# A change to a kernel

A Trainium2 kernel in raw Bass. Each change is traced through the code before it is run; then its result is given, and at the end why.

## The inputs

The reference program's inputs, by name, type and shape:

~~~text
x: float32 [8, 512, 256]
ctx_1024: float32 [8, 1601, 256]
L0_attn_past_kv: float32 [16, 16, 16]
L0_attn_W_qkv: float32 [256, 768]
L0_attn_gn_weight: float32 [16]
L0_attn_gn_bias: float32 [16]
L0_xattn_Wq: float32 [256, 256]
L0_xattn_bq: float32 [256]
L0_xattn_Wk: float32 [256, 256]
L0_xattn_bk: float32 [256]
L0_xattn_Wv: float32 [256, 256]
L0_xattn_bv: float32 [256]
L0_xattn_Wo: float32 [256, 256]
L0_xattn_bo: float32 [256]
L0_ffn_gate_w: float32 [8, 256]
L0_ffn_lb_bias: float32 [8]
L0_ffn_expert_gate_w: float32 [8, 128, 256]
L0_ffn_expert_up_w: float32 [8, 128, 256]
L0_ffn_expert_down_w: float32 [8, 256, 128]
L0_ffn_shared_gate_w: float32 [256, 256]
L0_ffn_shared_up_w: float32 [256, 256]
L0_ffn_shared_down_w: float32 [256, 256]
~~~

## The kernel

This version passes the check below. Parts that the changes do not touch are left out, as marked.

~~~python
from contextlib import ExitStack
import numpy as np
import concourse.bass as bass
from concourse import mybir
F32 = mybir.dt.float32
BF16 = mybir.dt.bfloat16
F32R = mybir.dt.float32r
ALU = mybir.AluOpType
ACT = mybir.ActivationFunctionType
AX = mybir.AxisListType
P = 128
B, T, D, H = 8, 512, 256, 16
HD = D // H
TT = T // P
KT = D // P
HT = P // HD
NT = B * TT
S = 1601
SC = -(-S // P)
EPS = 1e-5
def widths(total, step):
    return [min(step, total - i) for i in range(0, total, step)]
R_BANKS = 6
SPLIT_PASSES = ((1, 0), (0, 1), (0, 0))
Y_BANKS = (7, 6)
HPAIR = 2
R_BY_ACT = ("q", "k", "out")
def r_items(b):
    def score(c):
        return [("score", b, c, i) for i in range(TT)]
    def state(c):
        return [("state", b, c, f) for f in range(KT)]
# ... lines 33 to 46 stand in the diff
    with ExitStack() as ctx:
        def sb(name, shape, dt=F32):
            return ctx.enter_context(nc.sbuf_tensor(name, shape, dt))
        def sem(name):
            return ctx.enter_context(nc.semaphore(name))
        ps = ctx.enter_context(nc.psum_tensor("r_ps", [P, 8, 512], F32))
        ident = sb("r_ident", [P, P])
        decay = sb("r_decay", [P, H, P])
        qdecay = sb("r_qdecay", [P, KT, P])
        kscale = sb("r_kscale", [P, D])
# ... lines 57 to 62 left out
        past = sb("r_past", [P, KT, HD])
# ... lines 64 to 66 left out
        xn = sb("r_xn", [P, TT, D])
        xnT = [sb(f"r_xnT{part}", [P, KT, T], F32R) for part in ("_rounded", "_rest")]
# ... lines 69 to 72 left out
        kd = sb("r_kd", [P, TT, D])
        vz = sb("r_vz", [P, TT, H // 2, 4, HD])
        probs = sb("r_probs", [P, 2, H, P])
        state = sb("r_state", [P, TT, KT, P])
        stmp = sb("r_stmp", [P, KT, P])
        rT = sb("r_rT", [P, TT, KT, P])
        bst = sb("r_bst", [P, TT, 6])
        lmv = sb("r_lmv", [P, TT, 2])
        rbst = sb("r_rbst", [P, TT, 6])
# ... lines 82 to 87 stand in the diff
        std = sb("r_std", [P, TT])
        rstd = sb("r_rstd", [P, TT])
        ga = sb("r_ga", [P, KT])
        gbm = sb("r_gbm", [P, KT])
        y = sb("r_y", [P, KT, T])
        x_loaded, consts = sem("x_loaded"), sem("r_consts")
        filled, drained_v, drained_a = sem("r_filled"), sem("r_drained_v"), sem("r_drained_a")
# ... lines 95 to 100 stand in the diff
        x1_ready, vz_zero = sem("x1_ready"), sem("vz_zero")
        ident_loaded = sem("ident_loaded")
        rw_loaded, rw_rounded, rw_split = sem("rw_loaded"), sem("rw_rounded"), sem("rw_split")
        link_r = sem("r_link")
        NCONST = 10
        def wait_drained(engine, item):
            n = R_AT[item]
            engine.wait_ge(drained_a if item[0] in R_BY_ACT else drained_v, R_NTH[n])
        def read(engine, *item):
            engine.wait_ge(filled, R_AT[item] + 1)
            return ps[:, R_AT[item] % R_BANKS, :]
        block = ctx.enter_context(nc.Block())
        @block.sync
        def _(sp):
            sp.dma_start(x_all[:, 0:TT, :], io["x"][0].rearrange("(n p) d -> p n d", p=P)).then_inc(x_loaded, 16)
            sp.dma_start(ident[:], io["ident"]).then_inc(ident_loaded, 16)
            sp.dma_start(wqkv[:], io["wqkv"].rearrange("(k p) n -> p k n", p=P)).then_inc(rw_loaded, 16)
            for t, name in ((kscale, "kscale"), (qdecay, "qdecay"), (headmask, "headmask"),
# ... lines 119 to 121 left out
            for b in range(1, B):
                sp.wait_ge(x_loaded, 16 * b)
                sp.dma_start(x_all[:, b * TT:(b + 1) * TT, :],
                             io["x"][b].rearrange("(n p) d -> p n d", p=P)).then_inc(x_loaded, 16)
            cross_inputs.load(sp, io)
        @block.tensor
        def _(pe):
            def v_of(c, f):
                return vz[:, c, f * HT // 2:(f + 1) * HT // 2, 0:4:3, :]
# ... lines 131 to 137 stand in the diff
                if b:
                    pe.wait_ge(x1_ready, b * 2)
                for half in range(2):
                    for t in range(2):
                        for f in range(KT):
                            m = pe.transpose(ps[:, Y_BANKS[half], t * D + f * P:t * D + (f + 1) * P],
                                             y[:, f, (2 * half + t) * P:(2 * half + t + 1) * P], ident[:])
                    m.then_inc(y_filled, 1)
            def stats(b):
                pe.wait_ge(stats_ready, b + 1)
                pe.matmul(ps[:, R_BANKS, 0:2], meanw[:], rs2[:], start=True, stop=True).then_inc(stats_filled, 1)
            def turn_rows(b):
                pe.wait_ge(xn_ready, b + 1)
                for f in range(KT):
                    o = bank("xnT", b, f)
                    for t in range(TT):
                        m = pe.transpose(ps[:, o, t * P:(t + 1) * P], xn[:, t, f * P:(f + 1) * P], ident[:])
# ... lines 155 to 161 left out
            def project(kind, b):
                wait_drained(pe, ("xnT", b, KT - 1))
                part = 0 if kind == "q" else 1
                for f in range(KT):
                    product(ps[:, bank(kind, b, f), :],
                            lambda l, kk: w_parts[l][:, kk, part * D + f * P:part * D + (f + 1) * P],
                            lambda r, kk: xnT[r][:, kk, :]).then_inc(filled, 1)
            def values(b, c):
                o = bank("v", b, c)
                product(ps[:, o, D:2 * D], lambda l, kk: xnT[l][:, kk, c * P:(c + 1) * P],
# ... lines 172 to 177 left out
            def scores(b, c):
                banks = [bank("score", b, c, i) for i in range(TT)]
                for f in range(KT):
                    if c == 0:
                        pe.wait_ge(q_wide, b * KT * HPAIR + (f + 1) * HPAIR)
                    for i, o in enumerate(banks):
                        rows = slice(32 * i, 32 * (i + 1))
                        m = pe.matmul(ps[:, o, f * HPAIR * P:(f + 1) * HPAIR * P], kT[b % 2][rows, f, c * P:(c + 1) * P],
                                      qwide[b % 2][rows, f, :, c * P:(c + 1) * P], start=True, stop=True)
                        if f == KT - 1:
                            m.then_inc(filled, 1)
# ... lines 189 to 194 stand in the diff
            def output(b, c):
                wait_drained(pe, ("state", b, c - 1, KT - 1) if c else ("score", b, 0, TT - 1))
                if c == 1:
                    pe.wait_ge(q_decayed, b + 1)
                o = bank("out", b, c)
                for f in range(KT):
                    pe.matmul(ps[:, o, f * P:(f + 1) * P], past_bd[:, f, :], qT[b % 2][:, f, c * P:(c + 1) * P],
                              start=f == 0, stop=False, skip_group_check=True)
                    if c:
                        pe.matmul(ps[:, o, f * P:(f + 1) * P], state[:, c, f, :], qg[:, f, c * P:(c + 1) * P],
                                  start=False, stop=False, skip_group_check=True)
                for f in range(KT):
                    for odd in range(2):
                        for pair in range(HT // 2):
                            h = f * HT + 2 * pair + odd
                            m = pe.matmul(ps[32 * pair:32 * (pair + 1), o, f * P:(f + 1) * P],
                                          vz[:, c, h // 2, 2 * odd:2 * odd + 2, :].rearrange("p x d -> p (x d)"),
                                          probs[:, c % 2, h, :], start=False,
                                          stop=f == KT - 1 and odd == 1 and pair == HT // 2 - 1,
                                          tile_position=(0, 32 * pair), skip_group_check=True)
                m.then_inc(filled, 1)
            def batch(b):
                for c in range(TT):
                    values(b, c)
# ... lines 219 to 227 stand in the diff
                    turn_y(b - 1)
                scores(b, 2)
                if b < B - 1:
                    project("q", b + 1)
                states(b, 1)
                output(b, 1)
                scores(b, 3)
# ... lines 235 to 246 left out
            for b in range(B):
                batch(b)
            stats(B - 1)
            turn_y(B - 1)
        @block.scalar
        def _(act):
            def root(kind, b):
                act.wait_ge(var_ready, root_no(kind, b))
                nc.scalar.activation(std[:], var[:], ACT.Sqrt).then_inc(std_ready, 1)
            def widen(b, f):
                wait_drained(act, ("q", b, f))
# ... lines 258 to 263 stand in the diff
            def keep_q(b):
                for f in range(KT):
                    nc.scalar.activation(qT[b % 2][:, f, :], read(act, "q", b, f), ACT.Copy).then_inc(drained_a, 1)
                    widen(b, f)
            def keep_k(b):
                for f in range(KT):
                    nc.scalar.activation(kT[b % 2][:, f, :], read(act, "k", b, f), ACT.Copy).then_inc(drained_a, 1)
            def keep_out(b, c):
                nc.scalar.activation(rT[:, c].rearrange("p f t -> p (f t)"), read(act, "out", b, c)[:, 0:D],
# ... lines 273 to 281 stand in the diff
                    act.wait_ge(y_ready, b * KT)
                keep_out(b, 0)
                if b < B - 1:
                    keep_q(b + 1)
                if b:
                    root("second", b - 1)
                keep_out(b, 1)
# ... lines 289 to 302 stand in the diff
            root("second", B - 1)
        @block.gpsimd
        def _(pool):
            nc.gpsimd.memset(vz[:], 0.0).then_inc(vz_zero, 1)
            cross_inputs.preset(nc.gpsimd)
            pool.wait_ge(rw_rounded, 1)
            nc.gpsimd.tensor_tensor(w_parts[1][:], wqkv[:], w_parts[0][:], ALU.subtract).then_inc(rw_split, 1)
            pool.wait_ge(consts, 16 * NCONST)
            def decay_q(b):
# ... lines 312 to 315 left out
                nc.gpsimd.tensor_tensor(qg[:].rearrange("p k (c t) -> p k c t", c=TT),
                                        qT[b % 2][:].rearrange("p k (c t) -> p k c t", c=TT), qd,
                                        ALU.mult).then_inc(q_decayed, 1)
            def group_norm(b):
                pool.wait_ge(affine_ready, b + 1)
                nc.gpsimd.tensor_tensor(pool_carrier[:], ga[:], gbm[:], ALU.add)
                for f in range(KT):
                    nc.gpsimd.tensor_scalar(y[:, f, :].rearrange("p (c t) -> p c t", c=TT), rT[:, :, f, :], ga[:, f:f + 1], gbm[:, f:f + 1],
                                            ALU.mult, ALU.add).then_inc(y_ready, 1)
# ... lines 325 to 330 left out
        def _(dve):
            steps = [0]
            def link(ins):
                steps[0] += 1
                ins.then_inc(link_r, 1)
                dve.wait_ge(link_r, steps[0])
            def carry_wait():
                nc.vector.memset(carrier[:], 0.0)
            def row_moments(b):
                for t in range(TT):
                    ins = nc.vector.bn_stats(bst[:, t, :], x_all[:, b * TT + t, :])
                link(ins)
                carry_wait()
                for t in range(TT):
                    ins = nc.vector.bn_aggr(lmv[:, t, :], bst[:, t, :])
                link(ins)
# ... lines 347 to 360 stand in the diff
                    xb = x_all[:, b * TT + 2 * half:b * TT + 2 * half + 2, :]
                    nc.vector.tensor_tensor(xb, xb, ps[:, Y_BANKS[half], :].rearrange("p (t d) -> p t d", t=2),
                                            ALU.add).then_inc(x1_ready, 1)
                dve.wait_ge(x1_ready, b * 2 + 2)
                carry_wait()
                row_moments(b)
            def keep_second(b):
                out = ln2[:, b * TT:(b + 1) * TT, :]
                nc.vector.tensor_copy(out[:, :, 0], lmv[:, :, 0])
                dve.wait_ge(std_ready, root_no("second", b))
                link(nc.vector.reciprocal(out[:, :, 1], std[:]))
            def batch_moments(b):
                dve.wait_ge(chunk_stats, (b + 1) * TT)
                carry_wait()
                link(nc.vector.bn_aggr(rmv[:], rbst[:]))
                nc.vector.tensor_copy(rs2[:, 0:1], rmv[:, 0:1])
                nc.vector.scalar_tensor_tensor(out=rs2[:, 1:2], in0=rmv[:, 0:1], scalar=rmv[:, 0:1],
                                               in1=rmv[:, 1:2], op0=ALU.mult, op1=ALU.add).then_inc(stats_ready, 1)
            def batch_variance(b):
                dve.wait_ge(stats_filled, b + 1)
                link(nc.vector.tensor_copy(gs2[:], ps[:, R_BANKS, 0:2]))
                link(nc.vector.tensor_scalar(rmv[:, 0:1], gs2[:, 0:1], gs2[:, 0:1], None, ALU.mult))
                link(nc.vector.tensor_scalar(rmv[:, 1:2], gs2[:, 1:2], rmv[:, 0:1], EPS, ALU.subtract, ALU.add))
                nc.vector.tensor_copy(var[:], rmv[:, 1:2].broadcast_to([P, TT])).then_inc(var_ready, 1)
            def batch_affine(b):
                dve.wait_ge(std_ready, root_no("batch", b))
                link(nc.vector.reciprocal(rstd[:], std[:]))
                link(nc.vector.tensor_scalar(ga[:], gw[:], rstd[:, 0:1], None, ALU.mult))
                link(nc.vector.tensor_scalar(gbm[:], ga[:], gs2[:, 0:1], None, ALU.mult))
                nc.vector.tensor_tensor(gbm[:], gb[:], gbm[:], ALU.subtract).then_inc(affine_ready, 1)
            def keep_xnT(b):
                for f in range(KT):
                    o = read(dve, "xnT", b, f)
                    dve.wait_ge(rounded, b * KT + f + 1)
# ... lines 395 to 403 stand in the diff
                for i in range(TT):
                    o = read(dve, "score", b, c, i)
                    nc.vector.tensor_tensor(heads(probs[:, c % 2], i), o.rearrange("p (f t) -> p f t", f=KT),
                                            heads(decay, i), ALU.mult).then_inc(drained_v, 1)
            def states(b, c):
                for f in range(KT):
                    o = read(dve, "state", b, c, f)
                    if c == 0:
                        nc.vector.tensor_tensor(state[:, 1, f, :], o[:, 0:P], blockmask[:], ALU.mult).then_inc(drained_v, 1)
                    else:
                        wait_drained(dve, ("state", b, c - 1, f))
                        link(nc.vector.tensor_tensor(stmp[:, f, :], o[:, 0:P], blockmask[:], ALU.mult))
                        nc.vector.scalar_tensor_tensor(out=state[:, c + 1, f, :], in0=state[:, c, f, :],
                                                       scalar=chunkdecay[:, f:f + 1], in1=stmp[:, f, :],
                                                       op0=ALU.mult, op1=ALU.add).then_inc(drained_v, 1)
            def output(b, c):
                wait_drained(dve, ("out", b, c))
                nc.vector.bn_stats(rbst[:, c, :], rT[:, c].rearrange("p f t -> p (f t)")).then_inc(chunk_stats, 1)
# ... lines 422 to 433 stand in the diff
                values(b, 3)
# ... lines 435 to 443 stand in the diff
                if b:
                    second_moments(b - 1)
                states(b, 1)
                output(b, 1)
                if b:
# ... lines 449 to 458 stand in the diff
            mask_h = blockmask[:].rearrange("p (h e) -> p h e", h=HT).unsqueeze(1).broadcast_to([P, KT, HT, HD])
            for f in range(KT):
                ins = nc.vector.scalar_tensor_tensor(out=past_bd[:, f, :].rearrange("p (h e) -> p h e", h=HT),
# ... lines 462 to 468 stand in the diff
            batch_variance(B - 1)
            batch_affine(B - 1)
            second_moments(B - 1)
            keep_second(B - 1)
G = 4
GH = H // G
# ... lines 475 to 477 left out
XR = NB * HD
# ... lines 479 to 481 left out
FULL = S // 512
# ... lines 483 to 489 left out
NQ, NK = len(Q_COLS), len(K_COLS)
# ... lines 491 to 495 left out
BY_ACT = ("xnT", "q", "k", "v", "shift", "oT")
# ... lines 497 to 508 left out
def pieces_of(prev, following):
# ... lines 510 to 514 left out
    if prev:
        spread(0, (NORM_CHUNK, 4, 5, 7, 8), [("norm", G - 1), ("oT", 0), ("oT", 1), ("wo", 0), ("wo", 1)])
    for g in range(1, G):
        at[g][NORM_CHUNK].append(("norm", g - 1))
# ... lines 519 to 521 left out
    if following:
        q, k, v = q_pieces(), [k_pieces(f) for f in range(KT)], v_pieces()
        spread(0, (6, 9, 11, 12), [v[0], ("xnT", 0), ("xnT", 1), q[0]])
# ... lines 525 to 528 left out
def work_of(prev, following):
    first = [[[] for _ in range(SC)] for _ in range(G)]
    second = [[[] for _ in range(SC)] for _ in range(G)]
    early = 2 * 2 * AHEAD
    for g in range(G):
        if g < G - 1 or following:
# ... lines 535 to 537 left out
            for c in range(SC - AHEAD):
                n = 2 * -(-len(todo) // (2 * (SC - AHEAD - c)))
                first[g][c] += todo[0:2]
                second[g][c] += todo[2:n]
                todo = todo[n:]
            assert not todo
        if g < G - 2 or following:
            todo = maxima_items((g + 2) % G)[:early]
            for c in range(SC - AHEAD, SC):
                first[g][c] += todo[0:2]
                second[g][c] += todo[2:4]
                todo = todo[4:]
    pieces = pieces_of(prev, following)
    return [[(first[g][c], pieces[g][c], second[g][c]) for c in range(SC)] for g in range(G)]
def order(plan):
    return [item for group in plan for chunk in group for part in chunk for item in part]
def prologue_items():
    out = k_pieces(0) + [("xnT", f) for f in range(KT)] + q_pieces() + v_pieces()
# ... lines 556 to 562 left out
PLANS = [work_of(b > 0, b < B - 1) for b in range(B)]
PROLOGUE = prologue_items()
END = [("norm", G - 1), ("oT", 0), ("oT", 1), ("wo", 0), ("wo", 1)]
# ... lines 566 to 577 left out
def split_no(b, kind, f, i):
    if b == 0:
        ahead = {"q": NK + f * NQ, "k": f * (NK + KT * NQ)}
    else:
        ahead = {"q": f * NQ, "k": KT * NQ + f * NK}
    return b * SPLITS + ahead[kind] + i
class Stats:
    def __init__(self, nc, ctx):
        self.bst = ctx.enter_context(nc.sbuf_tensor("f_bst", [P, NT, 6], F32))
        self.mv = ctx.enter_context(nc.sbuf_tensor("f_mv", [P, NT, 2], F32))
        self.rows = (B - 1) * TT
class CrossInputs:
    def __init__(self, nc, ctx):
        def sb(name, shape):
            return ctx.enter_context(nc.sbuf_tensor(name, shape, F32))
        def sem(name):
            return ctx.enter_context(nc.semaphore(name))
# ... lines 595 to 599 left out
        self.vst = [sb(f"x_vst{g}", [P, SC, GH, HD + 1]) for g in range(G)]
# ... lines 601 to 619 left out
def cross_attention(nc, x_all, ln2, io, given, stats):
    with ExitStack() as ctx:
        def sb(name, shape, dt=F32):
            return ctx.enter_context(nc.sbuf_tensor(name, shape, dt))
        def sem(name):
            return ctx.enter_context(nc.semaphore(name))
# ... lines 626 to 642 left out
        xn, xnT = o_all, oT
# ... lines 644 to 651 left out
        filled, drained_v, drained_a = sem("w_filled"), sem("w_drained_v"), sem("w_drained_a")
        s_filled, exp_done, pv_used = sem("s_filled"), sem("exp_done"), sem("pv_used")
        pv_evac = sem("pv_evac")
        xn_ready, m_loaded = sem("x_xn_ready"), sem("m_loaded")
# ... lines 656 to 663 left out
        def split(engine, ops, dst, n, count, w):
            engine.wait_ge(drained_a, count)
            whole = rest[:, n % WHOLE, 0:w]
            ops.tensor_tensor(dst(0), whole, zero[:].broadcast_to([P, w]), ALU.add).then_inc(split_step, 1)
            engine.wait_ge(split_step, n + 1)
            ops.tensor_tensor(dst(1), whole, dst(0), ALU.subtract).then_inc(split_done, 1)
# ... lines 670 to 684 left out
        def _(sp):
# ... lines 686 to 692 left out
            def load_group(b, g, which="qk"):
                f, lo = g // 2, (g % 2) * GH * HD
# ... lines 695 to 699 left out
                for name, dst, src, parts in (("q", qst[g], q_dram, QPARTS), ("k", kst[g], k_dram, KPARTS)):
                    for half in range(2 if name in which else 0):
                        for n, part in enumerate(parts):
                            at = half * ROWS + n * HD
                            rows = src[b, f, part, lo:lo + GH * HD, :].rearrange("(j h d) c -> h d j c", h=2, d=HD)
                            sp.dma_start(dst[at:at + HD, :, :].bitcast(F32), rows[half]).then_inc(kq_loaded[g], 16)
# ... lines 706 to 750 left out
        def _(pe):
# ... lines 752 to 756 left out
            def fill(b, n, g=0):
                item = STREAM[n]
                kind = item[0]
                if n >= W_BANKS:
                    pe.wait_ge(drained_a if STREAM[n - W_BANKS][0] in BY_ACT else drained_v, NTH[n - W_BANKS])
                o = ps[:, WORK + n % W_BANKS, :]
                if kind == "xnT":
                    pe.wait_ge(xn_ready, b + 2)
                    for t in range(TT):
                        m = pe.transpose(o[:, t * P:(t + 1) * P], xn[:, t, item[1] * P:(item[1] + 1) * P], ident[:])
                elif kind == "q":
                    _, f, i = item
                    pe.wait_ge(drained_a, done(b, ("xnT", 1)))
                    c, w = Q_COLS[i]
                    for kk in range(KT):
                        m = pe.matmul(o[:, 0:w], wq[:, kk, f * P:(f + 1) * P], xnT[:, kk, c:c + w],
# ... lines 773 to 803 left out
                elif kind == "shift":
                    pe.wait_ge(drained_v, done(b, ("tails", item[1], PAIRS - 1, 1)))
# ... lines 806 to 809 left out
                elif kind == "norm":
# ... lines 811 to 813 left out
                elif kind == "oT":
                    pe.wait_ge(drained_v, done(b, ("norm", G - 1)))
# ... lines 816 to 826 left out
            def values(b, g, q):
# ... lines 828 to 836 left out
                for j in range(GH):
                    slot = (GH * x + issued(j)) % (2 * GH)
                    m = pe.matmul(ps[32 * j:32 * j + HD + 1, PV, :], vst[g][0:w, q, j, :],
# ... lines 840 to 843 left out
            def scores(b, g, c, pair):
                w = min(P, S - c * P)
                for h in (1, 0):
                    n = GH * (b * CHUNKS + g * SC + c) + issued(2 * pair + h)
                    if n >= S_BANKS:
                        pe.wait_ge(exp_done, n - S_BANKS + 1)
                    rows = slice(h * ROWS, h * ROWS + XR + MR)
                    pe.matmul(ps[0:w, n % S_BANKS, :], kst[g][rows, pair, c * P:c * P + w],
                              qst[g][rows, pair, :], start=True, stop=True).then_inc(s_filled, 1)
            def woven(b, g, c, pair, n, some):
                ahead = len(some) - 1 if some and all(item[0] == "max" for item in some) else 0
                for i in range(ahead):
                    fill(b, n + i, g)
                scores(b, g, c, pair)
                for i in range(ahead, len(some)):
# ... lines 859 to 864 left out
            for b in range(B):
                for g in range(G):
                    pe.wait_ge(m_loaded, MLOADS * (b * G + g + 1))
                    for c in range(SC):
                        first, pieces, second = PLANS[b][g][c]
# ... lines 870 to 872 left out
                        n = woven(b, g, c, 1, n + len(pieces), second)
# ... lines 874 to 882 left out
        def _(act):
            def drain(b, n, g=0):
# ... lines 885 to 893 left out
                elif kind == "v":
# ... lines 895 to 899 left out
                    nc.scalar.activation(v_all[0:w, c, :], o[0:w, 0:D], ACT.Copy).then_inc(drained_a, 1)
                elif kind == "xnT":
                    if b > 0:
                        act.wait_ge(drained_v, done(b, ("wo", 1)))
                    act.wait_ge(filled, n + 1)
                    nc.scalar.activation(xnT[:, item[1], :], o, ACT.Copy).then_inc(drained_a, 1)
                elif kind == "oT":
                    act.wait_ge(filled, n + 1)
                    nc.scalar.activation(oT[:, item[1], :], o, ACT.Copy).then_inc(drained_a, 1)
                elif kind == "shift":
# ... lines 910 to 912 left out
                    nc.scalar.activation(mrows[:], o[0:GH * MR, :], ACT.Copy).then_inc(drained_a, 1)
            def keep_whole(o, bias, i, w, n):
# ... lines 915 to 917 left out
                nc.scalar.activation(rest[:, i % WHOLE, 0:w], o[:, 0:w], ACT.Identity, bias=bias).then_inc(drained_a, 1)
            def evacuate(group):
                act.wait_ge(pv_used, group * SC)
                nc.scalar.activation(ou[:], ps[:, PV, :], ACT.Copy).then_inc(pv_evac, 1)
# ... lines 922 to 926 left out
            for b in range(B):
                for g in range(G):
                    for c in range(SC):
                        w = min(P, S - c * P)
                        for pair in range(2):
                            x = b * CHUNKS + g * SC + c
                            for s in range(GH * x + 2 * pair, GH * x + 2 * pair + 2):
# ... lines 934 to 936 left out
                                nc.scalar.activation(probs[0:w, s % (2 * GH), :], ps[0:w, s % S_BANKS, :],
                                                     ACT.Exp, scale=HD ** -0.5).then_inc(exp_done, 1)
                            if c == 1 and pair == 0 and (b or g):
                                if b and g == 0:
                                    act.wait_ge(drained_v, done(b - 1, ("norm", G - 2)))
                                elif b and g == 1:
                                    act.wait_ge(drained_v, done(b, ("norm", G - 1)))
                                elif g >= 2:
                                    act.wait_ge(drained_v, done(b, ("norm", g - 2)))
# ... lines 946 to 950 left out
            act.wait_ge(drained_v, done(B - 1, ("norm", G - 2)))
# ... lines 952 to 956 left out
        def _(pool):
            def place_v(g):
                for rows, lo, hi in ((P, 0, SC - 1), (S - (SC - 1) * P, SC - 1, SC)):
                    cols = slice(g * GH * HD, (g + 1) * GH * HD)
                    nc.gpsimd.tensor_tensor(
                        vst[g][0:rows, lo:hi, :, 0:HD],
                        v_all[0:rows, lo:hi, cols].rearrange("p c (j d) -> p c j d", d=HD),
                        bv[0:rows, cols].rearrange("p (j d) -> p j d", d=HD).unsqueeze(1).broadcast_to(
                            [rows, hi - lo, GH, HD]), ALU.add).then_inc(v_ready, 1)
            def add_bias(b):
                pool.wait_ge(xn_ready, b + 1)
                xb = x_all[:, b * TT:(b + 1) * TT, :]
                nc.gpsimd.tensor_tensor(xb, xb, bo[:].unsqueeze(1).broadcast_to([P, TT, D]), ALU.add).then_inc(biased, 1)
# ... lines 970 to 995 left out
        def _(dve):
            steps = [0]
            def link(ins):
                steps[0] += 1
                ins.then_inc(link_x, 1)
                dve.wait_ge(link_x, steps[0])
            def normalise(b):
                for t in range(TT):
                    row = b * TT + t
                    ins = nc.vector.tensor_scalar(xn[:, t, :], x_all[:, row, :], ln2[:, row, 0:1], ln2[:, row, 1:2],
                                                  ALU.subtract, ALU.mult)
                ins.then_inc(xn_ready, 1)
            def drain(b, n, g=0):
# ... lines 1009 to 1012 left out
                if kind == "max":
                    _, _, pair, half, t, i = item
                    nc.vector.tensor_reduce(out=mx[:, 2 * pair + half, t, i:i + 1], in_=o, axis=AX.X,
                                            op=ALU.max).then_inc(drained_v, 1)
                elif kind == "tails":
                    _, _, pair, half = item
                    ins = nc.vector.tensor_reduce(out=mx[:, 2 * pair + half, :, FULL],
# ... lines 1020 to 1023 left out
                    else:
                        ins.then_inc(drained_v, 1)
                elif kind == "norm":
                    lo = item[1] * GH * HD
                    if item[1] == 0 and b < B - 1:
                        dve.wait_ge(drained_a, done(b, ("xnT", 1)))
                    o4 = o.rearrange("p (t j e) -> p t j e", t=TT, j=GH)
                    link(nc.vector.reciprocal(rden[:], o4[:, :, :, HD]))
                    nc.vector.tensor_tensor(
                        o_all[:, :, lo:lo + GH * HD].rearrange("p t (j d) -> p t j d", d=HD),
                        o4[:, :, :, 0:HD], rden[:].unsqueeze(3).broadcast_to([P, TT, GH, HD]),
                        ALU.mult).then_inc(drained_v, 1)
                elif kind == "wo":
# ... lines 1037 to 1039 left out
                    nc.vector.tensor_tensor(xb, xb, o.rearrange("p (n d) -> p n d", n=2), ALU.add).then_inc(drained_v, 1)
            def shift_of(last, o, b, g):
# ... lines 1042 to 1048 left out
                nc.vector.tensor_tensor(mparts[:, :, :, 1], negm, mparts[:, :, :, 0],
                                        ALU.subtract).then_inc(drained_v, 1)
            def attended_moments():
                dve.wait_ge(drained_v, done(B - 1, ("wo", 1)))
                for t in range(stats.rows):
                    ins = nc.vector.bn_stats(stats.bst[:, t, :], x_all[:, t, :])
# ... lines 1055 to 1070 left out
            for b in range(B):
                for g in range(G):
                    for c in range(SC):
                        if g == 0 and c == 7 and b < B - 1:
                            dve.wait_ge(drained_a, done(b, ("oT", 1)) if b else done(LEADER, ("xnT", 1)))
# ... lines 1076 to 1084 left out
E = 8
# ... lines 1086 to 1091 left out
HTILES = NT // HALVES
# ... lines 1093 to 1108 left out
def feed_forward(nc, x_all, stats, io, out, rows):
    with ExitStack() as ctx:
        def sb(name, shape, dt=F32):
            return ctx.enter_context(nc.sbuf_tensor(name, shape, dt))
        def sem(name):
            return ctx.enter_context(nc.semaphore(name))
# ... lines 1115 to 1132 left out
        std = sb("f_std", [P, NT])
        rstd = sb("f_rstd", [P, NT])
        shift = sb("f_shift", [P, NT])
        xn = sb("f_xn", [P, NT, D])
        xnT = sb("f_xnT", [P, KT, NT * P])
        logitsT = sb("f_logitsT", [P, T])
        logits = sb("f_logits", [P, NT, E])
        score = sb("f_score", [P, NT, E])
# ... lines 1141 to 1143 left out
        second = sb("f_second", [P, NT, E])
# ... lines 1145 to 1178 left out
        var_ready, std_ready, xn_ready = sem("f_var"), sem("f_std_ready"), sem("f_xn_ready")
# ... lines 1180 to 1211 left out
        def wait_rows(engine, n):
            if n in BY_SCALAR:
                engine.wait_ge(xn_scaled, (BY_SCALAR.index(n) + 1) * TT)
            else:
                engine.wait_ge(xn_ready, by_vector.index(n) + 1)
        block = ctx.enter_context(nc.Block())
        @block.sync
        def _(sp):
# ... lines 1220 to 1230 left out
            for n in range(NG):
                h, i = divmod(n, HG)
                wait_rows(sp, n)
                sp.dma_start(rows.x[h][i * T:(i + 1) * T, :].rearrange("(t p) d -> p t d", p=P),
                             xn[:, n * TT:(n + 1) * TT, :]).then_inc(xn_stored[h], 16)
# ... lines 1236 to 1242 left out
            for n in range(NG):
                sp.wait_ge(down_drained, 2 * (n + 1))
                sp.wait_ge(added, TOPK * TT * (n + 1))
                sp.dma_start(out[n].rearrange("(t p) d -> p t d", p=P), x_all[:, n * TT:(n + 1) * TT, :]).then_inc(stored, 16)
# ... lines 1247 to 1403 left out
        def _(act):
            def root(n):
                act.wait_ge(var_ready, n + 1)
                nc.scalar.activation(std[:, ROOTS[n]], mv[:, ROOTS[n], 1], ACT.Sqrt).then_inc(std_ready, 1)
            def scale_rows(n):
                act.wait_ge(shift_ready, 1)
                for t in range(n * TT, (n + 1) * TT):
                    nc.scalar.activation(xn[:, t, :], x_all[:, t, :], ACT.Identity, bias=shift[:, t:t + 1],
                                         scale=rstd[:, t:t + 1]).then_inc(xn_scaled, 1)
            def keep_logitsT(h):
                act.wait_ge(logitsT_filled, h + 1)
                at_least(act, logits_filled, h)
                nc.scalar.activation(logitsT[:], ps[:, GATE, :], ACT.Copy).then_inc(logitsT_kept, 1)
            def keep_turned(n):
                for f in range(KT):
                    act.wait_ge(turned, n * KT + f + 1)
                    nc.scalar.activation(xnT[:, f, n * T:(n + 1) * T], ps[:, turn_bank(n) + f, :],
                                         ACT.Copy).then_inc(xnT_kept, 1)
            def sigmoid(h):
                act.wait_ge(logits_drained, h + 1)
                half = slice(h * HTILES, (h + 1) * HTILES)
                nc.scalar.activation(score[:, half, :], logits[:, half, :], ACT.Sigmoid).then_inc(score_ready, 1)
# ... lines 1426 to 1429 left out
            def keep_xT(q):
                act.wait_ge(xT_filled, q + 1)
                at_least(act, gu_filled, q - 1)
                nc.scalar.activation(xT[:, q % 2, :], ps[:, MISC + q % 2, 0:D], ACT.Copy).then_inc(xT_kept, 1)
# ... lines 1434 to 1437 left out
            def keep_y(q):
# ... lines 1439 to 1442 left out
                nc.scalar.activation(yt[:, k % Y_SLOTS, i, :], ps[:, DOWN + q % 2, 0:D], ACT.Copy).then_inc(y_kept, 1)
# ... lines 1444 to 1496 left out
        def _(dve):
            steps = [0]
            def link(ins):
                steps[0] += 1
                ins.then_inc(link_f, 1)
                dve.wait_ge(link_f, steps[0])
            def moments(tiles):
                for t in range(tiles.start, tiles.stop):
                    ins = nc.vector.bn_stats(bst[:, t, :], x_all[:, t, :])
                link(ins)
                for t in range(tiles.start, tiles.stop):
                    ins = nc.vector.bn_aggr(mv[:, t, :], bst[:, t, :])
                link(ins)
            def guard(n):
                nc.vector.tensor_scalar(mv[:, ROOTS[n], 1], mv[:, ROOTS[n], 1], EPS, None, ALU.add).then_inc(var_ready, 1)
            def invert(n):
                dve.wait_ge(std_ready, n + 1)
                link(nc.vector.reciprocal(rstd[:, ROOTS[n]], std[:, ROOTS[n]]))
            def find_shift(n):
                nc.vector.scalar_tensor_tensor(out=shift[:, ROOTS[n]], in0=mv[:, ROOTS[n], 0], scalar=-1.0,
                                               in1=rstd[:, ROOTS[n]], op0=ALU.mult, op1=ALU.mult).then_inc(shift_ready, 1)
            def normalise(n):
                for t in range(n * TT, (n + 1) * TT):
                    ins = nc.vector.tensor_scalar(xn[:, t, :], x_all[:, t, :], mv[:, t, 0:1], rstd[:, t:t + 1],
                                                  ALU.subtract, ALU.mult)
                ins.then_inc(xn_ready, 1)
            def keep_logits(h):
                dve.wait_ge(logits_filled, h + 1)
                filled = ps[:, GATE + 1, :].rearrange("p (t i e) -> p i t e", t=TT, i=HG)[:, :, :, 0:E]
                for i in range(HG):
                    ins = nc.vector.tensor_tensor(logits[:, h * HTILES + i * TT:h * HTILES + (i + 1) * TT, :], filled[:, i],
                                                  lb[:].unsqueeze(1).broadcast_to([P, TT, E]), ALU.add)
                ins.then_inc(logits_drained, 1)
            def multiply(number):
# ... lines 1531 to 1533 left out
                nc.vector.tensor_tensor(hid[:, number % 2, :], ps[:, UP, :], act_g[:, number % 2, :],
                                        ALU.mult).then_inc(hid_done, 1)
            def add_down(n):
                for half in range(2):
# ... lines 1538 to 1543 left out
                    nc.vector.tensor_tensor(xb, xb, ps[:, DOWN + half, :].rearrange("p (t d) -> p t d", t=2),
                                            ALU.add).then_inc(down_drained, 1)
                downs[0] += 2
            def choose(h):
                half = slice(h * HTILES, (h + 1) * HTILES)
                dve.wait_ge(score_ready, h + 1)
                for j in range(E):
                    for some, op in ((slice(0, j), ALU.is_ge), (slice(j + 1, E), ALU.is_gt)):
                        if some.start < some.stop:
                            ins = nc.vector.tensor_tensor(
# ... lines 1554 to 1560 left out
                for i in range(4):
                    a, b, by = cum[i % 2], cum[1 - i % 2], 2 ** i
                    ins = nc.vector.tensor_tensor(b[:, HTILES:, :], a[:, HTILES:, :], a[:, HTILES - by:2 * HTILES - by, :],
# ... lines 1564 to 1566 left out
                ins.then_inc(chosen_ready, 1)
# ... lines 1568 to 1602 left out
            def point_places(h, cs):
                ins = nc.vector.tensor_tensor(
                    to_place[:, cs, :], place_of[:, cs].unsqueeze(2).broadcast_to([P, cs.stop - cs.start, P]),
                    place_no[:].unsqueeze(1).broadcast_to([P, cs.stop - cs.start, P]), ALU.is_equal)
                if cs.stop == CHOICES:
                    ins.then_inc(placed, 1)
            def keep_second(h):
# ... lines 1610 to 1616 left out
                nc.vector.tensor_scalar(expert_of[:, h, :], tile_e[:], E - 1.0, float(P), ALU.min,
                                        ALU.mult).then_inc(tiles_ready, 1)
            def keep_ids(h):
# ... lines 1620 to 1622 left out
                nc.vector.scalar_tensor_tensor(out=ids[:, h, :], in0=id_parts[:, 1, :], scalar=float(P),
                                               in1=id_parts[:, 0, :], op0=ALU.mult, op1=ALU.add).then_inc(ids_ready, 1)
            def weigh_shares():
# ... lines 1626 to 1631 left out
                nc.vector.tensor_reduce(out=sums[:, E:2 * E], in_=chosen[:].rearrange("p n e -> p e n"), axis=AX.X,
                                        op=ALU.add).then_inc(sums_ready, 1)
            def weigh_tokens():
# ... lines 1635 to 1644 left out
                ins = nc.vector.tensor_reduce(out=weight[:, :, 0], in_=share[:], axis=AX.X, op=ALU.add)
                ins.then_inc(wmean_ready, 1)
                dve.wait_ge(wmean_ready, 1)
            def expert_multiply(q):
                dve.wait_ge(e_silu, q + 1)
                at_least(dve, eT_filled, q - 1)
                nc.vector.tensor_tensor(e_hid[:, q % 2, :], ps[:, GATE + q % 2, P:2 * P], e_act[:, q % 2, :],
                                        ALU.mult).then_inc(e_done, 1)
# ... lines 1653 to 1676 left out
            for t in (beats, cum[0], cum[1], etiles[0], etiles[1]):
                ins = nc.vector.memset(t[:], 0.0)
# ... lines 1679 to 1725 left out
def build(nc, io, out, stage=3):
    with ExitStack() as ctx:
        x_all = ctx.enter_context(nc.sbuf_tensor("x_all", [P, NT, D], F32))
        ln2 = ctx.enter_context(nc.sbuf_tensor("ln2", [P, NT, 2], F32))
# ... lines 1730 to 1744 left out
def shape_constants():
# ... lines 1746 to 1753 left out
    kscale = np.repeat(gamma[None, :] ** (P - i)[:, None].astype(f), HD, axis=1)
# ... lines 1755 to 1811 left out
~~~

## The check

Each version is built for the chip and then run in the instruction-level simulator with its race detector on. The run must end, and the outputs must be finite and agree with the reference within bounds. A version can fail by a data race, a semaphore race, a deadlock, NaN or inf, wrong values, a read of memory that it has not written, or a refusal by the build. The simulator fills memory that was never written with NaN and refuses most reads of bytes that still belong to an earlier tile. The race detector takes semaphore waits and drains, with what follows from them, as order. Queue order serves between TensorE's matmuls and transposes, except in the row-tile case below; on another engine it does not order a compute instruction's write after an earlier compute instruction's read, whatever the distance. It also counts as data races, when nothing orders them, two engines on one PSUM bank and 32-partition quadrant, reads included; two matmuls from different row tiles of one tiling mode into one bank and quadrant; and two Pool instructions in which different Q7 cores both read or both write the same 16 partitions, the cores being counted from each operand's start partition. A wait on an engine's compute instruction covers its earlier compute instructions. Most reads of SBUF or PSUM bytes last written under another tensor's name are refused, padding included.

## Change 1, to the kernel above

~~~diff
--- before.py
+++ after.py
@@ -33,14 +33,13 @@
     def ahead(kind):
         return [(kind, b + 1, f) for f in range(KT)] if b < B - 1 else []
     out = [[("out", b, c)] for c in range(TT)]
-    return ([("v", b, c) for c in range(TT)] + score(0) + score(1) + ahead("xnT") + state(0) + out[0] + score(2) + ahead("q")
+    return ([("v", b, c) for c in range(TT)] + score(0) + ahead("xnT") + score(1) + state(0) + out[0] + score(2) + ahead("q")
             + state(1) + out[1] + score(3) + ahead("k") + state(2) + out[2] + out[3])
 R_STREAM = [(kind, 0, f) for kind in ("xnT", "q", "k") for f in range(KT)] + [item for b in range(B) for item in r_items(b)]
 R_AT = {item: n for n, item in enumerate(R_STREAM)}
 R_NTH = [sum((item[0] in R_BY_ACT) == (last[0] in R_BY_ACT) for item in R_STREAM[:n + 1])
          for n, last in enumerate(R_STREAM)]
-R_ROOTS = [("norm", 0)] + [root for b in range(B) for root in (
-    [("norm", b + 1)] * (b < B - 1) + [("batch", b - 1), ("second", b - 1)] * (b > 0))] + [("batch", B - 1), ("second", B - 1)]
+R_ROOTS = [(kind, b) for b in range(B) for kind in ("batch", "second")]
 def root_no(kind, b):
     return R_ROOTS.index((kind, b)) + 1
 def retention(nc, x_all, ln2, io, cross_inputs):
@@ -82,6 +81,10 @@
         rmv = sb("r_rmv", [P, 2])
         rs2 = sb("r_rs2", [P, 2])
         gs2 = sb("r_gs2", [P, 2])
+        nbst = sb("r_nbst", [P, TT, 6])
+        nlmv = sb("r_nlmv", [P, TT, 2])
+        nvar, nstd = sb("r_nvar", [P, TT]), sb("r_nstd", [P, TT])
+        nrstd, nmr = sb("r_nrstd", [P, TT]), sb("r_nmr", [P, TT])
         var = sb("r_var", [P, TT])
         carrier = sb("r_carrier", [P, 1])
         pool_carrier = sb("r_pool_carrier", [P, KT])
@@ -95,6 +98,7 @@
         rounded, chunk_stats = sem("r_rounded"), sem("r_chunk_stats")
         var_ready, std_ready = sem("var_ready"), sem("std_ready")
         xn_ready, past_ready = sem("xn_ready"), sem("past_ready")
+        rows_var, rows_std, rows_scaled, v_kept = sem("r_rows_var"), sem("r_rows_std"), sem("r_rows_scaled"), sem("r_v_kept")
         q_wide, q_decayed = sem("q_wide"), sem("q_decayed")
         stats_ready, stats_filled = sem("stats_ready"), sem("stats_filled")
         affine_ready, y_ready, y_filled = sem("affine_ready"), sem("y_ready"), sem("y_filled")
@@ -131,7 +135,10 @@
             def bank(*item):
                 n = R_AT[item]
                 if n >= R_BANKS:
-                    wait_drained(pe, R_STREAM[n - R_BANKS])
+                    last = R_STREAM[n - R_BANKS]
+                    wait_drained(pe, last)
+                    if last[0] == "v":
+                        pe.wait_ge(v_kept, last[1] * TT + last[2] + 1)
                 return n % R_BANKS
             def turn_y(b):
                 pe.wait_ge(y_ready, (b + 1) * KT)
@@ -189,6 +196,7 @@
             def states(b, c):
                 if c == 0:
                     wait_drained(pe, ("v", b, TT - 1))
+                    pe.wait_ge(v_kept, (b + 1) * TT)
                 for f in range(KT):
                     pe.matmul(ps[:, bank("state", b, c, f), 0:P], kd[:, c, f * P:(f + 1) * P],
                               v_of(c, f), start=True, stop=True).then_inc(filled, 1)
@@ -219,9 +227,9 @@
                     if c == 1 and b:
                         stats(b - 1)
                 scores(b, 0)
-                scores(b, 1)
                 if b < B - 1:
                     turn_rows(b + 1)
+                scores(b, 1)
                 states(b, 0)
                 output(b, 0)
                 if b:
@@ -258,6 +266,18 @@
                 for x in range(HPAIR):
                     nc.scalar.activation(qwide[b % 2][:, f, x, :], qT[b % 2][:, f, :], ACT.Copy,
                                          scale=headmask[:, x:x + 1]).then_inc(q_wide, 1)
+            def root_rows(b):
+                act.wait_ge(rows_var, b + 1)
+                nc.scalar.activation(nstd[:], nvar[:], ACT.Sqrt).then_inc(rows_std, 1)
+            def normalise_rows(b):
+                act.wait_ge(rows_scaled, b + 1)
+                for t in range(TT):
+                    ins = nc.scalar.activation(xn[:, t, :], x_all[:, b * TT + t, :], ACT.Identity,
+                                               bias=nmr[:, t:t + 1], scale=nrstd[:, t:t + 1])
+                ins.then_inc(xn_ready, 1)
+            def keep_v(b, c):
+                nc.scalar.activation(vz[:, c, :, 0:4:3, :], read(act, "v", b, c)[:, D:2 * D].rearrange(
+                    "p (h x d) -> p h x d", x=2, d=HD), ACT.Copy).then_inc(v_kept, 1)
             def round_rows(b):
                 for f in range(KT):
                     nc.scalar.activation(xnT[0][:, f, :], read(act, "xnT", b, f), ACT.Copy).then_inc(rounded, 1)
@@ -273,9 +293,13 @@
                                      ACT.Copy).then_inc(drained_a, 1)
             def batch(b):
                 if b < B - 1:
-                    root("norm", b + 1)
+                    normalise_rows(b + 1)
+                keep_v(b, 0)
+                keep_v(b, 1)
                 if b:
                     root("batch", b - 1)
+                keep_v(b, 2)
+                keep_v(b, 3)
                 if b < B - 1:
                     round_rows(b + 1)
                 if b:
@@ -289,14 +313,19 @@
                 if b < B - 1:
                     keep_k(b + 1)
                 keep_out(b, 2)
+                if b < B - 2:
+                    root_rows(b + 2)
                 keep_out(b, 3)
-            root("norm", 0)
+            root_rows(0)
+            normalise_rows(0)
             act.wait_ge(rw_loaded, 16)
             nc.scalar.activation(w_parts[0][:], wqkv[:], ACT.Copy).then_inc(rw_rounded, 1)
             round_rows(0)
             act.wait_ge(consts, 16 * NCONST)
             keep_q(0)
             keep_k(0)
+            act.wait_ge(vz_zero, 1)
+            root_rows(1)
             for b in range(B):
                 batch(b)
             root("batch", B - 1)
@@ -347,14 +376,24 @@
                 nc.vector.tensor_scalar(var[:], lmv[:, :, 1], EPS, None, ALU.add).then_inc(var_ready, 1)
             def normalise_moments(b):
                 dve.wait_ge(x_loaded, b * 16 + 16)
-                row_moments(b)
-            def normalise(b):
-                dve.wait_ge(std_ready, root_no("norm", b))
-                link(nc.vector.reciprocal(rstd[:], std[:]))
                 for t in range(TT):
-                    ins = nc.vector.tensor_scalar(xn[:, t, :], x_all[:, b * TT + t, :],
-                                                  lmv[:, t, 0:1], rstd[:, t:t + 1], ALU.subtract, ALU.mult)
-                ins.then_inc(xn_ready, 1)
+                    ins = nc.vector.bn_stats(nbst[:, t, :], x_all[:, b * TT + t, :])
+                link(ins)
+                if b:
+                    dve.wait_ge(rows_scaled, b)
+                for t in range(TT):
+                    ins = nc.vector.bn_aggr(nlmv[:, t, :], nbst[:, t, :])
+                link(ins)
+                if b:
+                    dve.wait_ge(rows_std, b)
+                nc.vector.tensor_scalar(nvar[:], nlmv[:, :, 1], EPS, None, ALU.add).then_inc(rows_var, 1)
+            def scale_rows(b):
+                dve.wait_ge(rows_std, b + 1)
+                if b:
+                    dve.wait_ge(xn_ready, b)
+                link(nc.vector.reciprocal(nrstd[:], nstd[:]))
+                nc.vector.scalar_tensor_tensor(out=nmr[:], in0=nlmv[:, :, 0], scalar=-1.0, in1=nrstd[:],
+                                               op0=ALU.mult, op1=ALU.mult).then_inc(rows_scaled, 1)
             def second_moments(b):
                 for half in range(2):
                     dve.wait_ge(y_filled, b * 2 + (half + 1))
@@ -395,9 +434,7 @@
                     nc.vector.tensor_tensor(xnT[1][:, f, :], o, xnT[0][:, f, :], ALU.subtract).then_inc(drained_v, 1)
             def values(b, c):
                 o = read(dve, "v", b, c)
-                nc.vector.tensor_tensor(kd[:, c, :], o[:, 0:D], kscale[:], ALU.mult)
-                nc.vector.tensor_copy(vz[:, c, :, 0:4:3, :], o[:, D:2 * D].rearrange(
-                    "p (h x d) -> p h x d", x=2, d=HD)).then_inc(drained_v, 1)
+                nc.vector.tensor_tensor(kd[:, c, :], o[:, 0:D], kscale[:], ALU.mult).then_inc(drained_v, 1)
             def scores(b, c):
                 def heads(of, i):
                     return of.rearrange("p (f i x) t -> p i f (x t)", f=KT, x=HPAIR)[:, i]
@@ -422,12 +459,8 @@
             def batch(b):
                 if b:
                     batch_moments(b - 1)
-                if b < B - 1:
-                    normalise_moments(b + 1)
                 values(b, 0)
                 values(b, 1)
-                if b < B - 1:
-                    normalise(b + 1)
                 if b:
                     batch_variance(b - 1)
                 values(b, 2)
@@ -435,9 +468,9 @@
                 if b:
                     batch_affine(b - 1)
                 scores(b, 0)
-                scores(b, 1)
                 if b < B - 1:
                     keep_xnT(b + 1)
+                scores(b, 1)
                 states(b, 0)
                 output(b, 0)
                 scores(b, 2)
@@ -449,10 +482,14 @@
                     keep_second(b - 1)
                 scores(b, 3)
                 states(b, 2)
+                if b < B - 2:
+                    normalise_moments(b + 2)
                 output(b, 2)
+                if b < B - 2:
+                    scale_rows(b + 2)
                 output(b, 3)
             normalise_moments(0)
-            normalise(0)
+            scale_rows(0)
             keep_xnT(0)
             dve.wait_ge(consts, 16 * NCONST)
             past_h = past[:].unsqueeze(2).broadcast_to([P, KT, HT, HD])
@@ -462,7 +499,8 @@
                                                      in0=past_h[:, f], scalar=float(D), in1=mask_h[:, f],
                                                      op0=ALU.mult, op1=ALU.mult)
             ins.then_inc(past_ready, 1)
-            dve.wait_ge(vz_zero, 1)
+            normalise_moments(1)
+            scale_rows(1)
             for b in range(B):
                 batch(b)
             batch_moments(B - 1)
~~~

### Trace

1. The diff, hunk by hunk.
- r_items: `ahead("xnT")` moves before `score(1)`; shifts R_AT, the R_NTH entries that the moved items look up, and their PSUM banks within 0 to 5. R_ROOTS loses "norm"; touches var_ready, std_ready counts.
- New SBUF tensors nbst, nlmv, nvar, nstd, nrstd, nmr; 192 bytes per partition.
- New semaphores rows_var, rows_std, rows_scaled, v_kept.
- PE `bank`: extra wait on v_kept when the bank last held a "v" item.
- PE `states`: wait v_kept ≥ (b+1)·4.
- PE `batch`: turn_rows(b+1) before scores(b,1).
- ScalarE: root_rows, normalise_rows (writes xn), keep_v (reads a "v" bank, columns 256:512, writes vz).
- ScalarE batch and prologue: new calls; the vz_zero wait moves here.
- VectorE: normalise_moments and scale_rows on the new buffers.
- VectorE `values`: only the kd product remains, now carrying drained_v.
- VectorE batch and prologue: keep_xnT before scores(b,1); row statistics run two batches ahead.

2. Stream numbers. The prologue holds n = 0..5 (xnT 0,1; q 2,3; k 4,5). A batch with b < 7 has 4+4+2+4+2+1+4+2+2+1+4+2+2+2 = 36 items. Batch 0: v at 6..9 (banks 0..3), score(0) at 10..13, xnT(1) at 14, 15, score(1) at 16..19, state(0) at 20, 21. Batch 3 starts at n = 114 and batch 7 at n = 258, both bank 0. PE issues values, scores(b,0), turn_rows, scores(b,1), states, which matches the list. VectorE drains values, scores(b,0), keep_xnT, scores(b,1), states in that same order, so R_NTH agrees with drained_v. Each "v" item still gives exactly one drained_v increment.

3. Roots. root_no gives batch 0 → 1, second 0 → 2, batch 1 → 3, second 7 → 16. var_ready is now raised by batch_variance(0), second_moments(0), batch_variance(1), and so on, which is 1, 2, 3. ScalarE takes root("batch", b-1) then root("second", b-1). Is `var` rewritten while the Sqrt reads it? batch_variance(b) follows keep_second(b-1), which waits std_ready at root_no("second", b-1). The write in row_moments follows batch_affine's wait on the "batch" root. Both are covered.

4. The new row-statistics chain, first trip. VectorE: x_loaded ≥ 16, bn_stats into nbst, link, bn_aggr into nlmv, link, nvar, rows_var = 1. ScalarE root_rows(0) writes nstd, rows_std = 1. scale_rows(0) writes nrstd (linked) and nmr, rows_scaled = 1. normalise_rows(0) writes xn, xn_ready = 1, and PE's turn_rows(0) waits for that. Every new name is written before its first read. nmr = −mean·rstd, so scale·x + bias = (x − mean)·rstd, the old value up to rounding. Pointer scale and bias are SBUF [128,1] fp32 operands, legal on ScalarE.

5. Rewrites in that chain.
- nbst: the earlier bn_aggr reads were linked.
- nlmv: `dve.wait_ge(rows_scaled, b)` covers the read in scale_rows(b-1) and the nvar op before it.
- nvar: `dve.wait_ge(rows_std, b)`.
- nstd: root_rows(b) waits rows_var ≥ b+1, raised after the linked reciprocal of b−1.
- nrstd, nmr: `dve.wait_ge(xn_ready, b)` covers normalise_rows(b-1).
- xn: normalise_rows(b+1) follows round_rows(b) on ScalarE, whose `read(act, "xnT", b, 1)` waits filled past PE's last transpose of xn.

The last trip is normalise_moments(7) in batch 5 and normalise_rows(7) in batch 6, with counts 8 and 8. The removed `normalise` took along its std_ready wait on the "norm" root, which has no producer any more; rstd is now written only in batch_affine, behind the links.

6. Can the waits form a cycle? Prologue: root_rows(1) needs rows_var = 2, and VectorE reaches it after keep_xnT(0), which needs rounded from round_rows(0), issued earlier on ScalarE. Batch 0: score banks n = 12, 13 need v_kept 1, 2, and xnT banks n = 14, 15 need v_kept 3, 4; all four keep_v calls come before round_rows(1). For b > 0, root("batch", b-1) sits between keep_v(b,1) and keep_v(b,2) and needs stats(b-1), which PE issues after values(b,1) with only stats_ready to wait for. root_rows(b+2) follows keep_out(b,2) and needs normalise_moments(b+2), which VectorE issues before output(b,2) and after states(b,2). scale_rows(b+2) then finds rows_std = b+3 and xn_ready ≥ b+2. No cycle appears in the printed lines; PE lines 235 to 246 are left out.

7. vz. The memset is covered by `act.wait_ge(vz_zero, 1)` before keep_v(0,0). PE reads vz in states and output, both behind `pe.wait_ge(v_kept, (b + 1) * TT)`. keep_v(b,c) overwrites vz after a wait on filled for ("v", b, c), a later PE instruction than output(b-1,3), so the earlier reads are done. The shapes [128,8,2,16] agree on both sides. Bank reuse by PE waits for both drained_v and v_kept, with index last[1]·4 + last[2] + 1 equal to 1 for (0,0) and 32 for (7,3). The SBUF side holds.

8. The "v" bank now has two readers. For ("v",0,0), n = 6, bank 0:
- VectorE: `o = read(dve, "v", b, c)` waits filled ≥ 7, then reads `o[:, 0:D]` on all 128 partitions.
- ScalarE: `read(act, "v", b, c)[:, D:2 * D]` waits filled ≥ 7 and reads the same bank on all 128 partitions.

Does any wait order these two reads? VectorE's `values` waits only on filled; v_kept is awaited by PE alone. ScalarE's latest wait on VectorE before keep_v(0,0) is rows_scaled ≥ 2, raised by scale_rows(1), which precedes values(0,0) in VectorE's queue and so says nothing about it. VectorE's latest waits on ScalarE are rows_std ≥ 2 and xn_ready ≥ 1, both raised before keep_v(0,0). A path through PE would need filled ≥ 7 to follow one of the reads, but both reads follow it. The xnT banks, also read by both engines, have `dve.wait_ge(rounded, b * KT + f + 1)` between the readers; the "v" banks have no such line. The Trainium skill, "PSUM — Partial Sum Buffer", states that a ScalarE read and a VectorE read on one bank and quadrant collide even at disjoint columns, and the check counts such a pair as a data race. The pair is unordered on bank 0 in batch 0, again on bank 1 for ("v",0,1) at filled ≥ 8, and at the start of each batch through n = 258.

9. Weighing. The counts, the statistics chain, vz and the wait graph close on printed lines, and the new operands are legal. The one fault found is the unordered pair of ScalarE keep_v and VectorE values on the same PSUM bank and all four quadrants. It lacks order on every schedule and is met at the first item of batch 0, right after a prologue that traced clean. The run is expected to stop with a data race, a PSUM bank conflict on bank 0.

Verdict before the run: it fails with a data race (chance of passing: 3 in 100).

### Result

The version failed with a data race.

~~~text
PsumBankConflict: PSUM bank conflict (core 0): Activation READ(r_ps) and the earlier DVE READ(r_ps) both use PSUM bank 0, partitions 0-31, and nothing orders them: the earlier instruction is DVE instruction #27 and engine Activation is only synchronized with DVE instructions through #26.
Prior Instruction I-2535 : DVE TensorTensor wait:S[r_filled]>=7 out=[dt.float32@r_kd_set:[[1024, 128], [1, 256]]] in=[dt.float32@r_ps_set:[[4096, 128], [1, 256]], dt.float32@r_kscale_set:[[256, 128], [1, 256]]] op=AluOpType.mult  update:S[r_drained_v]++1
Current Instruction I-2087 : ACT Activation wait:S[r_filled]>=7 out=[dt.float32@r_vz_set:[[2048, 128], [64, 8], [48, 2], [1, 16]]] in=[dt.float32@r_ps_set+256:[[4096, 128], [1, 256]], 0, 1, 0] func=ActivationFunctionType.Copy  update:S[r_v_kept]++1
~~~

## Trying a fix

Step 8 found it: I-2535 is the `kd` product of `values(0,0)`, DVE #27; I-2087 is `keep_v(0,0)`; both wait only `r_filled` >= 7. The readers of each "v" bank need an order; `drained_v` already marks the first one's end, so `keep_v` can await it.

~~~diff
--- before.py
+++ after.py
@@ -277,4 +277,5 @@
                 ins.then_inc(xn_ready, 1)
             def keep_v(b, c):
+                wait_drained(act, ("v", b, c))
                 nc.scalar.activation(vz[:, c, :, 0:4:3, :], read(act, "v", b, c)[:, D:2 * D].rearrange(
                     "p (h x d) -> p h x d", x=2, d=HD), ACT.Copy).then_inc(v_kept, 1)
~~~

Every `keep_v` now starts after the `kd` product on its bank, and PE already awaits both readers before reuse. The new risk is a cycle: `values(b, 0)` and `values(b, 1)` precede `batch_variance(b - 1)`, which feeds the root before `keep_v(b, 2)`; `values(b, 2)` and `values(b, 3)` precede `batch_affine`. Neither needs a later ScalarE step, so none closes. The counts and buffers stay as traced; a fault in left-out lines remains possible. Chance of passing: 90 in 100.

The patched version passed the check.

The run confirms that the added wait removes the reported race, and no other fault or deadlock shows in the simulator; the patched version was not run on a chip. The patch cures the fault and keeps all of change 1. It gives up the overlap of the two reads of one "v" bank and fixes which of them comes first. The reverse order, with VectorE's `values` waiting on `v_kept` before its product, is another place to mend; it was not run.

## Why change 1 failed

The rule stands in the check and in the Trainium skill, "PSUM — Partial Sum Buffer": two engines may not access one bank and 32-partition quadrant at once, reads and disjoint columns included. Before the change VectorE alone read both halves of a "v" bank, so no order between readers on two engines was needed there.

A chip would be harmed when the reads overlap: the skill reports `PSUM_COLLISION`, status 1004, and wrong data for colliding readers.

The trace in hindsight. Step 8 decided it, and its claim about ScalarE's latest wait on VectorE, rows_scaled ≥ 2, holds. Steps 6 and 7 rested partly on left-out PE lines (the end of `values` and of `batch`) for the absence of a cycle and for output(b-1,3) preceding the next "v" fill. The patched version adds one wait in `keep_v` and passes, so in the simulator it settles those doubts and the statistics chain of steps 4 and 5. The trace named no second fault; the later "v" pairs it listed are the same fault, which the failing run did not reach.

To carry over. When a change moves part of a PSUM drain to a second engine, check that the two readers are ordered, by a wait on the other's completion semaphore or by a chain of waits that leads to it; a shared wait on the matmul's semaphore does not order ScalarE and VectorE reads of one bank and quadrant, even at disjoint columns.
